# A change to a kernel

A Trainium2 kernel in raw Bass for eight cores. Each change is traced through the code before it is run; then its result is given, and at the end why.

## The inputs

From the reference program:

~~~python
kernel_name = 'mk_prb_d1_jaxref_1024_67bb10'
def setup_inputs(seed: int = 0):
    np.random.seed(seed)
    _w = jnp.asarray
    def _L0_attn_setup():
        import jax, jax.numpy as jnp
        import numpy as np
        DIM = 1024
        HEADS = 16
        HEAD_DIM = 64
        WINDOW = 64
        key = jax.random.key(seed)
        ks = jax.random.split(key, 9)
        s = lambda fan_in: 1.0 / np.sqrt(fan_in)
        x = jax.random.normal(ks[0], (2, 2048, DIM), dtype=jnp.float32)
        W1 = jax.random.uniform(ks[1], (DIM, DIM), jnp.float32, -s(DIM), s(DIM))
        b1 = jax.random.uniform(ks[2], (DIM,), jnp.float32, -s(DIM), s(DIM))
        W2 = jax.random.uniform(ks[3], (DIM, DIM), jnp.float32, -s(DIM), s(DIM))
        b2 = jax.random.uniform(ks[4], (DIM,), jnp.float32, -s(DIM), s(DIM))
        Wg = jax.random.uniform(ks[5], (3 * HEADS * HEAD_DIM, DIM), jnp.float32, -s(DIM), s(DIM))
        bg = jax.random.uniform(ks[6], (3 * HEADS * HEAD_DIM,), jnp.float32, -s(DIM), s(DIM))
        Wo = jax.random.uniform(ks[7], (DIM, HEADS * HEAD_DIM), jnp.float32, -s(HEADS * HEAD_DIM), s(HEADS * HEAD_DIM))
        bo = jax.random.uniform(ks[8], (DIM,), jnp.float32, -s(HEADS * HEAD_DIM), s(HEADS * HEAD_DIM))
        return {'x': x, 'W1': W1, 'b1': b1, 'W2': W2, 'b2': b2, 'Wg': Wg, 'bg': bg, 'Wo': Wo, 'bo': bo}
    _L0_attn_in = _L0_attn_setup()
    def _L0_ffn_setup():
        import jax, jax.numpy as jnp
        import numpy as np
        B, S, D, E, H, K = (4, 2048, 1024, 8, 4096, 2)
        EPS = 1e-06
        def _ln(x, scale, bias):
            m = jnp.mean(x, axis=-1, keepdims=True)
            v = jnp.mean(jnp.square(x - m), axis=-1, keepdims=True)
            return (x - m) * jax.lax.rsqrt(v + EPS) * scale + bias
        key = jax.random.key(seed)
        ks = jax.random.split(key, 4)
        s1 = 1.0 / np.sqrt(D)
        s2 = 1.0 / np.sqrt(H)
        return {'x': jax.random.normal(ks[0], (B, S, D), jnp.float32), 'router_ln_scale': jnp.ones((D,), jnp.float32), 'router_ln_bias': jnp.zeros((D,), jnp.float32), 'router_w': jax.random.normal(ks[1], (E, D), jnp.float32) * s1, 'router_b': jnp.zeros((E,), jnp.float32), 'expert_ln_scale': jnp.ones((E, D), jnp.float32), 'expert_ln_bias': jnp.zeros((E, D), jnp.float32), 'w1': jax.random.normal(ks[2], (E, H, D), jnp.float32) * s1, 'b1': jnp.zeros((E, H), jnp.float32), 'w2': jax.random.normal(ks[3], (E, D, H), jnp.float32) * s2, 'b2': jnp.zeros((E, D), jnp.float32)}
    _L0_ffn_in = _L0_ffn_setup()
    _d = {
        "L0_attn_x": _L0_attn_in["x"],
        "L0_attn_W1": _L0_attn_in["W1"],
        "L0_attn_b1": _L0_attn_in["b1"],
        "L0_attn_W2": _L0_attn_in["W2"],
        "L0_attn_b2": _L0_attn_in["b2"],
        "L0_attn_Wg": _L0_attn_in["Wg"],
        "L0_attn_bg": _L0_attn_in["bg"],
        "L0_attn_Wo": _L0_attn_in["Wo"],
        "L0_attn_bo": _L0_attn_in["bo"],
        "L0_ffn_router_ln_scale": _L0_ffn_in["router_ln_scale"],
        "L0_ffn_router_ln_bias": _L0_ffn_in["router_ln_bias"],
        "L0_ffn_router_w": _L0_ffn_in["router_w"],
        "L0_ffn_router_b": _L0_ffn_in["router_b"],
        "L0_ffn_expert_ln_scale": _L0_ffn_in["expert_ln_scale"],
        "L0_ffn_expert_ln_bias": _L0_ffn_in["expert_ln_bias"],
        "L0_ffn_w1": _L0_ffn_in["w1"],
        "L0_ffn_b1": _L0_ffn_in["b1"],
        "L0_ffn_w2": _L0_ffn_in["w2"],
        "L0_ffn_b2": _L0_ffn_in["b2"],
    }
    _x0 = _d["L0_attn_x"]
    _d["L0_attn_x"] = jax.random.normal(jax.random.fold_in(jax.random.key(seed), 1), (8, 4096, 1024), dtype=_x0.dtype)
    del _x0
    return _d
~~~

## The kernel

This version passes the check below. Parts that the changes do not touch are left out, as marked.

~~~python
import itertools
import numpy as np
import ml_dtypes
import concourse.bass as bass
import concourse.mybir as mybir
from concourse.bass_utils import run_bass_kernel_spmd
F32 = mybir.dt.float32
BF16 = mybir.dt.bfloat16
I32 = mybir.dt.int32
AF = mybir.ActivationFunctionType
ALU = mybir.AluOpType
AX = mybir.AxisListType
D = 1024
T = 4096
NE = 8
HID = 4096
DC = D // 128
TT = T // 128
NPAIR = 8
IB = T // 512
NBB = T // 512
BLK = 256
NPAIRB, NSING = 32, 7
NUNIT = 2 * NPAIRB + NSING
NSLOT = NUNIT * 128
SEQ = [u for j in range(NPAIRB) for u in [(2 * j, 2 * j + 1)] + ([(2 * NPAIRB + j // 4,)] if j % 4 == 3 and j // 4 < NSING else [])]
NBLK = len(SEQ)
UPTO = [0] + list(itertools.accumulate(len(u) for u in SEQ))
PARITY = [sum(len(SEQ[a]) for a in range(b % 2, b + 1, 2)) for b in range(NBLK)]
NCNT = T // 128
# ... lines 31 to 46 stand in the diff
LAG = 3
# ... lines 48 to 53 stand in the diff
        for ib in range(IB):
# ... lines 55 to 90 stand in the diff
    for k in range(1, n):
        order += [("first", k), ("second", k - 1)]
    return order + [("second", n - 1)]
C_PRI, C_E, C_THR, C_CNT = 0, NE, 2 * NE, 3 * NE
C_BLK = C_CNT + NCNT
C_P = C_BLK + NBLK * NE
C_TOK = C_P + 1
C_Q = C_TOK + TT
# ... lines 99 to 114 left out
def build_nc():
    nc = bass.Bass("TRN2", target_bir_lowering=False)
    def dram(name, shape, dtype, kind):
        return nc.dram_tensor(name, shape, dtype, kind=kind).ap()
# ... lines 119 to 127 left out
    wexp_h = dram("wexp", [NE * 4 * 128, 16384], F32, "ExternalInput")
# ... lines 129 to 132 left out
    wbf_h = dram("wbf_hbm", [NE * 4 * 128, 16384], BF16, "Internal")
# ... lines 134 to 136 left out
    sem = nc.alloc_semaphore
    s_cbf, s_cf, s_pp, s_rb, s_bgr = sem("s_cbf"), sem("s_cf"), sem("s_pp"), sem("s_rb"), sem("s_bgr")
    s_mlpw1, s_mlpw2 = [sem("s_mlpw10"), sem("s_mlpw11")], sem("s_mlpw2")
    s_x = [sem("s_x0"), sem("s_x1")]
    s_wot, s_bo = sem("s_wot"), sem("s_bo")
    s_wg = [sem(f"s_wg{i}") for i in range(3)]
    s_xr = [sem("s_xr0"), sem("s_xr1")]
    s_nst = [sem("s_nst0"), sem("s_nst1")]
    s_yst = [sem("s_yst0"), sem("s_yst1")]
    s_conv = [sem(f"s_conv{i}") for i in range(NCONV)]
    s_dve, s_act, s_pool = sem("s_dve"), sem("s_act"), sem("s_pool")
    s_const, s_stat, s_rstd, s_xn, s_nrm = sem("s_const"), sem("s_stat"), sem("s_rstd"), sem("s_xn"), sem("s_nrm")
    s_tr, s_xev, s_rmm = sem("s_tr"), sem("s_xev"), sem("s_rmm")
    s_rws, s_brw, s_cb, s_cbs = sem("s_rws"), sem("s_brw"), sem("s_cb"), sem("s_cbs")
    s_mm1, s_a1, s_mm2, s_a2 = sem("s_mm1"), sem("s_a1"), sem("s_mm2"), sem("s_a2")
    s_lgt, s_hot, s_pfx, s_gap, s_gexp, s_pay, s_widx = (
        sem("s_lgt"), sem("s_hot"), sem("s_pfx"), sem("s_gap"), sem("s_gexp"), sem("s_pay"), sem("s_widx"))
# ... lines 154 to 160 stand in the diff
    s_b2 = [sem("s_b20"), sem("s_b21")]
    s_yg, s_ysc = [sem("s_yg0"), sem("s_yg1")], [sem("s_ysc0"), sem("s_ysc1")]
    s_xtr, s_xe, s_m1, s_h, s_m2 = sem("s_xtr"), sem("s_xe"), sem("s_m1"), sem("s_h"), sem("s_m2")
    s_accb, s_acc = sem("s_accb"), sem("s_acc")
    top = [16512]
    def sb(name, shape, dtype):
        n = int(np.prod(shape[1:])) * (2 if dtype == BF16 else 4)
        t = nc.alloc_sbuf_tensor_at(name, shape, dtype, offset=top[0])
        top[0] += (n + 31) // 32 * 32
        return t
    cbf = sb("cbf", [128, 384], BF16)
    ident, upper, ones = cbf[:, 0:128], cbf[:, 128:256], cbf[:, 256:384]
    bgr = sb("bgr", [128, 24], F32)
    bgv = sb("bgv", [128, 8], BF16)
# ... lines 175 to 182 left out
    a2T = sb("a2T", [128, DC, T], BF16)
# ... lines 184 to 202 left out
    cb = sb("cb", [128, NE], F32)
    region2 = region1 + 65536
    assert top[0] <= region2
    top[0] = region1
    unorm = sb("unorm", [128, NPAIR, T], BF16)
    xb = sb("xb", [128, 2, 4, D], F32)
# ... lines 209 to 226 stand in the diff
    rt = [sb(f"rt{i}", [128, TT, NE], F32) for i in range(4)]
    hot1 = sb("hot1", [128, TT, NE], F32)
    hot2 = sb("hot2", [128, TT, NE], F32)
    hotb = sb("hotb", [128, TT, NE], BF16)
    rm = sb("rm", [128, TT, 8], F32)
    ne = sb("ne", [128, 16, NE], F32)
# ... lines 233 to 235 left out
    cmps = sb("cmps", [128, 2 * TT, 8], F32)
# ... lines 237 to 243 left out
    top[0] = region2 + 12288 + 16384
    wot_sb = sb("wot_sb", [128, DC, D], BF16)
    xr = sb("xr", [128, 2, D], F32)
    yt = sb("yt", [128, 2, D], F32)
    cvec2 = sb("cvec2", [1, D], BF16)
    bo_sb = yt[0:1, 0, :]
    assert top[0] <= region3
    top[0] = region0
# ... lines 252 to 256 left out
    assert top[0] <= region2 + 12288 + 16384
    top[0] = region2 + 12288 + 16384
    acc = sb("acc", [128, 2, 2, D], F32)
    top[0] = region3
    hT = sb("hT", [128, 2, 8, BLK], BF16)
    bank = nc.alloc_psum_tensor("bank", [128, 8, 512], F32)
# ... lines 263 to 271 stand in the diff
        return bass.IndirectOffsetOnAxis(ap=lists[:, c, 0:1].bitcast(I32), axis=0)
    def sync_program(sy):
        sy.dma_start(pp[:], pp_h[:]).then_inc(s_pp, 16)
        for bb in range(2):
            sy.dma_start(xb[:, bb, :, :], x_h[bb * 512:(bb + 1) * 512, :].rearrange(
                "(t p) d -> p t d", p=128)).then_inc(s_x[bb], 16)
            if bb == 0:
                sy.dma_start(cbf[:], cbf_h[:]).then_inc(s_cbf, 16)
                sy.dma_start(bgr[:], bg_h[:]).then_inc(s_bgr, 16)
                sy.dma_start(cf[:], cf_h[:]).then_inc(s_cf, 16)
                sy.dma_start(rbb[:], rb_h.broadcast_to([128, NE])).then_inc(s_rb, 16)
        for bb in range(NBB):
            par = bb % 2
            sy.wait_ge(s_nrm, bb + 1)
            if bb >= 2:
                sy.wait_ge(s_nst[par], 16 * (bb // 2))
            sy.dma_start(nrm_h[bb * 512:(bb + 1) * 512, :].rearrange("(t p) d -> p t d", p=128),
                         nrmbf[:, par, :, :]).then_inc(s_nst[par], 16)
            if bb + 2 < NBB:
                sy.wait_ge(s_x[par], 16 * (bb // 2 + 1))
                sy.dma_start(xb[:, par, :, :], x_h[(bb + 2) * 512:(bb + 3) * 512, :].rearrange(
                    "(t p) d -> p t d", p=128)).then_inc(s_x[par], 16)
        sy.wait_ge(s_fill, 1)
        sy.dma_start(slot_h.rearrange("(p c) k -> p c k", p=128), fill[:]).then_inc(s_fillst, 16)
# ... lines 296 to 307 stand in the diff
            if t + 2 < TT:
                sy.wait_ge(s_xr[par], 16 * (t // 2 + 1))
                sy.dma_start(xr[:, par, :], x_h[(t + 2) * 128:(t + 3) * 128, :]).then_inc(s_xr[par], 16)
        sy.wait_ge(s_yst[0], 16 * TT // 2)
        sy.wait_ge(s_yst[1], 16 * TT // 2)
    def gpsimd_program(g):
        n_pool = 0
        last_token, last_row = g.to_reg(T - 1), g.to_reg(NE * 512 - 1)
        def step(ins):
            nonlocal n_pool
            n_pool += 1
            ins.then_inc(s_pool, 1)
            g.wait_ge(s_pool, n_pool)
        def convert(i):
# ... lines 322 to 329 stand in the diff
        def projection_weights(pr, si):
            if pr:
                g.wait_ge(s_wg[si], 16 * pr)
            col = si * D + pr * 128
            g.dma_start(wgs[:, si, :, :], wgt_h[:, col:col + 128].rearrange(
                "(c p) n -> p c n", p=128)).then_inc(s_wg[si], 16)
        step(g.memset(mhalf[:], -0.5))
        for bb in range(NBB):
            par = bb % 2
            a, rs1, rs2, rr = (rst[:, par, :, i:i + 1] for i in range(4))
            var = mv[:, :, 1:2]
            half = mhalf[:].unsqueeze(2)
# ... lines 342 to 349 left out
            step(g.tensor_tensor(rs2, a, half, ALU.pow))
            g.tensor_tensor(rr, rs1, rs2, ALU.mult).then_inc(s_rstd, 1)
            if bb == 0:
                g.dma_start(w2ta[:], w2ta_h.rearrange("(c p) j -> p c j", p=128)).then_inc(s_mlpw2, 16)
            if bb == 2:
                for si in range(3):
                    projection_weights(0, si)
            if bb >= 4:
                convert(bb - 4)
        n_conv = 4
# ... lines 360 to 366 stand in the diff
                    n_conv += 1
                    if pr == 2 and n_scat < 2 * TT:
                        if n_scat == 0:
                            g.wait_ge(s_fillst, 16)
                            g.wait_ge(s_pay, 1)
                        for _ in range(8):
                            j, t = divmod(n_scat, TT)
# ... lines 374 to 378 left out
        g.wait_ge(s_S, PER * (NPAIR - 1))
        g.dma_start(wot_sb[:], wot_h.rearrange("(c p) d -> p c d", p=128)).then_inc(s_wot, 16)
        g.wait_ge(s_av, PER * (NPAIR - 1))
        g.dma_start(bo_sb, bo_h[:]).then_inc(s_bo, 16)
        for i in range(NCONV):
            g.wait_ge(s_conv[i], 16 * len(range(i, 64, NCONV)))
# ... lines 385 to 415 left out
        def sums_in(b):
            for ts, unit in enumerate(SEQ[b]):
                g.indirect_dma_start(
                    out=acc[:, b % 2, ts, :], out_offset=None, in_=y_h[:], in_offset=token(unit),
                    bounds_check=last_token, oob_is_err=False).then_inc(s_yg[b % 2], 16)
        def sums_out(b):
            g.wait_ge(s_acc, 2 * UPTO[b + 1])
            for ts, unit in enumerate(SEQ[b]):
                g.indirect_dma_start(
# ... lines 425 to 431 stand in the diff
        rows_in(0)
        rows_in(1)
        bias_in(0)
        g.wait_ge(s_grp, n_groups)
        weights(0, 2)
        weights(0, 3)
        g.wait_ge(s_yst[0], 16 * TT // 2)
        g.wait_ge(s_yst[1], 16 * TT // 2)
# ... lines 440 to 450 left out
    def tensor_program(t):
        t.wait_ge(s_brw, 1)
        t.matmul(bank[:, 7, 256:264], ones_f[:], brs[:], start=True, stop=True).then_inc(s_cb, 1)
        t.wait_ge(s_cbf, 16)
        def turn(bb):
            for i in range(4):
                tt = bb * 4 + i
                t.wait_ge(s_xn, tt + 1)
                if tt >= 2:
                    t.wait_ge(s_xev, tt - 1)
                for c in range(DC):
                    ins = t.transpose(bank_bf(tt % 2)[:, c * 128:(c + 1) * 128],
                                      xnbf[:, i, c * 128:(c + 1) * 128], ident)
                ins.then_inc(s_tr, 1)
# ... lines 465 to 467 left out
            for i in range(4):
                tt = bb * 4 + i
                t.wait_ge(s_xev, tt + 1)
                for kc in range(DC):
                    ins = t.matmul(bank[:, 7, tt * 8:tt * 8 + 8], xnst[:, bb % 2, kc, i * 128:(i + 1) * 128],
                                   rws[:, kc, :], start=(kc == 0), stop=(kc == DC - 1))
                ins.then_inc(s_rmm, 1)
        turn(0)
        for bb in range(NBB):
            for jc in range(DC):
                if bb == 0 and jc % 4 == 0:
                    t.wait_ge(s_mlpw1[jc // 4], 16)
                if bb == NBB - 1 and jc == 2:
                    t.wait_ge(s_xev, TT)
# ... lines 482 to 488 left out
                for kc in range(DC):
                    ins = t.matmul(bank[:, 2 + jc % 2, :], w1ta[:, kc, jc * 128:(jc + 1) * 128],
                                   xnst[:, bb % 2, kc, :], start=(kc == 0), stop=(kc == DC - 1))
                ins.then_inc(s_mm1, 1)
            if bb + 1 < NBB:
                turn(bb + 1)
# ... lines 495 to 497 left out
            for dc in range(DC):
                n = bb * DC + dc
                if n >= 3:
                    t.wait_ge(s_a2, n - 2)
                for jc in range(DC):
                    ins = t.matmul(bank[:, 4 + n % 3, :], w2ta[:, jc, dc * 128:(dc + 1) * 128], a1bf[:, jc, :],
# ... lines 504 to 598 stand in the diff
            if k >= LAG:
                values(k - LAG)
        t.wait_ge(s_ex, NSTEP)
        def turn_tokens(b, half):
            if b or half:
                t.wait_ge(s_xe, 2 * b + half)
            t.wait_ge(s_xg[b % 2], 16 * PARITY[b])
            for c in range(4):
                for ts in range(len(SEQ[b])):
                    kc = 4 * half + c
# ... lines 609 to 615 stand in the diff
            next(between)
# ... lines 617 to 623 stand in the diff
            nu = len(SEQ[b])
            if which == "first":
                t.wait_ge(s_w[q], 16 * (b + 1))
                if q == 0:
                    t.wait_ge(s_xe, 2 * (b + 1))
                for js in range(8):
# ... lines 630 to 632 left out
                    for kc in range(DC):
                        ins = t.matmul(bank[:, m % 3, (js % 2) * BLK:(js % 2) * BLK + 128 * nu],
                                       wq[q][:, kc * 1024 + js * 128:kc * 1024 + js * 128 + 128],
                                       xeT[:, b % 2, kc, 0:128 * nu], start=(kc == 0), stop=(kc == DC - 1))
                    ins.then_inc(s_m1, 1)
                if q in (1, 2) and b + 1 < NBLK:
                    turn_tokens(b + 1, q - 1)
            else:
                t.wait_ge(s_h, 8 * (k + 1))
                for ts in range(nu):
                    if q == 0 and b:
                        t.wait_ge(s_acc, 2 * UPTO[b - 1] + 2 * min(ts + 1, len(SEQ[b - 1])))
                    for js in range(8):
                        for dch in range(2):
                            ins = t.matmul(bank[:, 4 + 2 * ts + dch, :], hT[:, k % 2, js, ts * 128:(ts + 1) * 128],
                                           wq[q][:, 8192 + js * 1024 + dch * 512:8192 + js * 1024 + (dch + 1) * 512],
                                           start=(q == 0 and js == 0), stop=(q == 3 and js == 7))
                ins.then_inc(s_m2, 1)
    def scalar_program(sc):
        for bb in range(NBB):
            for jc in range(DC):
                if bb == 0 and jc == 0:
                    sc.wait_ge(s_pp, 16)
                sc.wait_ge(s_mm1, bb * DC + jc + 1)
                if jc == 0 and bb:
                    sc.wait_ge(s_mm2, DC * bb)
                sc.activation(a1bf[:, jc, :], bank[:, 2 + jc % 2, :], AF.Silu, bias=b1a[:, jc:jc + 1]).then_inc(s_a1, 1)
            for dc in range(DC):
                n = bb * DC + dc
                sc.wait_ge(s_mm2, n + 1)
                sc.activation(a2T[:, dc, bb * 512:(bb + 1) * 512], bank[:, 4 + n % 3, :],
                              AF.Identity, bias=b2a[:, dc:dc + 1]).then_inc(s_a2, 1)
        sc.wait_ge(s_gap, 1)
        sc.activation(rm[:, :, 4:5], rm[:, :, 3:4], AF.Exp).then_inc(s_gexp, 1)
        for k in range(NSTEP):
            n = sum(p[3] for p in steps[k][4])
            sc.wait_ge(s_S, k + 1)
            if k >= RING:
                sc.wait_ge(s_av, k - RING + 1)
# ... lines 672 to 678 stand in the diff
            if q == 0:
                sc.wait_ge(s_ep[b % 4], 16 * (b // 4 + 1))
            for js in range(8):
                n = k * 8 + js
                if js % 2 == 0:
                    sc.wait_ge(s_m1, n + 2)
                if js == 0 and k >= 2:
                    sc.wait_ge(s_m2, k - 1)
                sc.activation(hT[:, k % 2, js, 0:n_tok], bank[:, (n // 2) % 3, (js % 2) * BLK:(js % 2) * BLK + n_tok],
                              AF.Gelu, bias=epar[:, b % 4, q * 8 + js:q * 8 + js + 1]).then_inc(s_h, 1)
    def vector_program(v):
        done = 0
        def step(ins):
            nonlocal done
            done += 1
            ins.then_inc(s_dve, 1)
            v.wait_ge(s_dve, done)
# ... lines 696 to 698 left out
        v.tensor_tensor(rws[:], rw, rlns.unsqueeze(2).broadcast_to([128, DC, NE]), ALU.mult).then_inc(s_rws, 1)
        step(v.tensor_tensor(brw[:], rw, rlnb.unsqueeze(2).broadcast_to([128, DC, NE]), ALU.mult))
        v.reduce_sum(brs[:].unsqueeze(2), brw[:].rearrange("p c e -> p e c"), axis=AX.X).then_inc(s_brw, 1)
        def statistics(bb):
            v.wait_ge(s_x[bb % 2], 16 * (bb // 2 + 1))
            for i in range(4):
                for h in range(2):
                    ins = v.bn_stats(st[:, i, h, :], xb[:, bb % 2, i, h * 512:(h + 1) * 512])
            step(ins)
            for i in range(4):
                ins = v.bn_aggr(mv[:, i, :], st[:, i, :, :].rearrange("p h s -> p (h s)"))
            ins.then_inc(s_stat, 1)
        def normalize(bb):
            par = bb % 2
# ... lines 713 to 715 left out
            for i in range(4):
                v.tensor_scalar(xnbf[:, i, :], xb[:, par, i, :], mv[:, i, 0:1], rst[:, par, i, 1:2],
                                ALU.subtract, ALU.mult).then_inc(s_xn, 1)
            v.tensor_copy(r2[:, bb * 4:bb * 4 + 4], rst[:, par, :, 2])
            if bb >= 2:
                v.wait_ge(s_nst[par], 16 * (bb // 2))
            for i in range(4):
                ins = v.tensor_scalar(nrmbf[:, par, i, :], xb[:, par, i, :], mv[:, i, 0:1], rst[:, par, i, 3:4],
                                      ALU.subtract, ALU.mult)
            ins.then_inc(s_nrm, 1)
        def columns(bb):
            for i in range(4):
                tt = bb * 4 + i
                v.wait_ge(s_tr, tt + 1)
# ... lines 730 to 732 left out
                v.tensor_copy(xnst[:, bb % 2, :, i * 128:(i + 1) * 128],
                              bank_bf(tt % 2).rearrange("p (c t) -> p c t", c=DC)).then_inc(s_xev, 1)
# ... lines 735 to 737 left out
        v.tensor_tensor(cb[:], bank[:, 7, 256:264], rbb[:], ALU.add).then_inc(s_cbs, 1)
# ... lines 739 to 747 left out
        v.wait_ge(s_rmm, TT)
# ... lines 749 to 762 left out
        v.tensor_tensor(hotb[:], hot1[:], hot2[:], ALU.add).then_inc(s_hot, 1)
# ... lines 764 to 770 left out
        src, dst = 0, 1
        for d in (1, 2, 4, 8, 16):
            v.tensor_copy(rt[dst][:, 0:d, :], rt[src][:, 0:d, :])
            step(v.tensor_tensor(rt[dst][:, d:TT, :], rt[src][:, d:TT, :], rt[src][:, 0:TT - d, :], ALU.add))
            src, dst = dst, src
        total = rt[src]
        units, prs, odd, some, place, upto, first_p, tmp = (ne[:, i, :] for i in range(8))
        far, near, limit = (ne[:, i, :] for i in range(8, 11))
        iota = cf[:, C_E:C_E + NE]
        def running(dst, op, a, b):
            w = dst.shape[-1]
            chain = (dst, a, b, dst)
# ... lines 783 to 856 left out
        step(v.tensor_tensor(single, single, who, ALU.add))
# ... lines 858 to 860 left out
        v.tensor_scalar(eidx[:], eb[:], 128.0, cf[:, C_P:C_P + 1], ALU.mult, ALU.add)
        step(v.scalar_tensor_tensor(widf[:], eb[:].unsqueeze(2).broadcast_to([128, NBLK, 4]), 512.0,
                                    cf[:, C_Q:C_Q + 4].unsqueeze(1).broadcast_to([128, NBLK, 4]), ALU.mult, ALU.add))
        step(v.scalar_tensor_tensor(widf[:], same[:].unsqueeze(2).broadcast_to([128, NBLK, 4]), float(SKIP),
                                    widf[:], ALU.mult, ALU.add))
        v.tensor_copy(widx[:], widf[:]).then_inc(s_widx, 1)
# ... lines 867 to 909 stand in the diff
        for j in range(2):
            v.tensor_copy(pay[:, j, :, 0:1].bitcast(I32), cf[:, C_TOK:C_TOK + TT].unsqueeze(2))
# ... lines 912 to 960 stand in the diff
            v.wait_ge(s_xtr, 2 * b + half + 1)
            if b >= 2:
                v.wait_ge(s_m1, 32 * (b - 1))
            for c in range(4):
                kc = 4 * half + c
                n_tok = 128 * len(SEQ[b])
                ins = v.tensor_scalar(xeT[:, b % 2, kc, 0:n_tok], bank_bf(3)[:, c * 256:c * 256 + n_tok],
                                      epar[:, b % 4, 32 + kc:33 + kc], epar[:, b % 4, 40 + kc:41 + kc],
# ... lines 969 to 980 stand in the diff
                for half in range(2):
                    tokens_half(b + 1, half)
            par = b % 2
            v.wait_ge(s_yg[par], 16 * PARITY[b])
            v.wait_ge(s_b2[par], 16 * (b // 2 + 1))
            v.wait_ge(s_lists, 16)
            for ts, unit in enumerate(SEQ[b]):
                v.scalar_tensor_tensor(acc[:, par, ts, :], b2s[:, par, :], gate[:, unit, :], acc[:, par, ts, :],
                                       ALU.mult, ALU.add).then_inc(s_accb, 1)
            v.wait_ge(s_accb, UPTO[b + 1])
            v.wait_ge(s_m2, 4 * (b + 1))
            for ts, unit in enumerate(SEQ[b]):
                for dch in range(2):
                    v.scalar_tensor_tensor(acc[:, par, ts, dch * 512:(dch + 1) * 512], bank[:, 4 + 2 * ts + dch, :],
                                           gate[:, unit, :], acc[:, par, ts, dch * 512:(dch + 1) * 512],
                                           ALU.mult, ALU.add).then_inc(s_acc, 1)
# ... lines 997 to 1038 left out
~~~

## The check

Each version is built for the chip and then run in the instruction-level simulator with its race detector on. The run must end, and the outputs must be finite and agree with the reference within bounds. A version can fail by a data race, a semaphore race, a deadlock, NaN or inf, wrong values, a read of memory that it has not written, or a refusal by the build. The simulator fills memory that was never written with NaN and refuses most reads of bytes that still belong to an earlier tile.

## Change 1, to the kernel above

~~~diff
--- before.py
+++ after.py
@@ -31,16 +31,31 @@
 FAR = 16384
 SKIP = 1 << 20
 NCONV = 3
+def first_query(m):
+    return max(128 * m - 64, 0)
+def queries(m):
+    return 64 if m in (0, TT) else 128
+def tiles_of(ib):
+    return list(range(4 * ib, 4 * ib + 4)) + ([TT] if ib == IB - 1 else [])
+def piece(J, c0, ms):
+    tiles, c = [], c0
+    for m in ms:
+        tiles.append((m, c, queries(m), m == J))
+        c += queries(m)
+    return J, c0, first_query(ms[0]), c - c0, tiles
 def steps_of(ib):
     d = 4 * ib
-    side = [(d + 1, 0, 64, 448, (0, 128))]
-    if d + 4 < TT:
-        side.append((d + 4, 448, 448, 64, (0, 64)))
-    diagonal = [[(d, 0, 0, 512, (64, 64))], side, [(d + 2, 0, 192, 320, (0, 128)), (d + 3, 320, 320, 192, (0, 128))]]
-    out = [[(J, 0, 0, 512, None)] for J in range(d)]
+    four = tiles_of(ib)[0:4]
+    out = [[piece(J, 0, four)] for J in range(d)]
+    if ib == IB - 1:
+        for s in range(TT // 8):
+            out.insert(5 * s + 9, [piece(8 * s + i, 64 * i, [TT]) for i in range(8)])
+    diagonal = [[piece(d, 0, four)], [piece(d + 1, 0, four[1:]), piece(d + 3, 384, four[3:])], [piece(d + 2, 0, four[2:])]]
     for place, step in zip((2, 4, 6) if ib == 1 else (2, 5, 8), diagonal):
         out.insert(place, step)
     return out
+def has_mask(pieces):
+    return any(t[3] for p in pieces for t in p[4])
 LEN = [len(steps_of(ib)) for ib in range(IB)]
 PER = sum(LEN)
 NSTEP = NPAIR * PER
@@ -48,6 +63,7 @@
 RING = 4
 EVAC = 2
 NGRP = 24
+HE = 65
 def all_steps():
     out = []
     for pr in range(NPAIR):
@@ -55,36 +71,69 @@
             for i, pieces in enumerate(steps_of(ib)):
                 out.append((pr, ib, i, i == LEN[ib] - 1, pieces))
     return out
-NS_QK, NS_V, NS_EDGE = 216, 66, 1300
+NS_QK, NS_V, NS_EDGE = 216, 58, 1300
 WO_FROM = 24
+TAIL = 13
+def units(group):
+    kind, a, i = group
+    if kind == "qkv":
+        return (8, NS_QK) if i < 16 else (32, NS_V)
+    if kind == "turn":
+        return len(tiles_of(a % IB)), 60
+    return (8 if kind == "bo" else 9), NS_QK
 def filler():
-    plan, done = [], []
-    cost = [NS_QK] * 128 + [NS_V] * 256
-    ends = [8 * (i + 1) for i in range(16)] + [128 + 32 * (i + 1) for i in range(8)]
+    groups, plan, done = [("qkv", 0, i) for i in range(NGRP)], [], []
+    finished = len(groups)
+    due, left = [], 0
+    ends = list(itertools.accumulate(LEN))
     for pr in range(NPAIR):
         last = pr == NPAIR - 1
-        if last:
-            cost, ends = [NS_QK] * (16 + 9 * 2 * (TT - 4)), [8, 16] + [16 + 9 * (i + 1) for i in range(2 * (TT - 4))]
-        edges = [sum(LEN[:ib]) + LAG for ib in range(IB)]
-        first, until = (WO_FROM, PER + LAG) if last else (LAG, PER - 4)
+        todo = ([("bo", dch, 0) for dch in range(2)] + [("out", tt, dch) for tt in range(TT - 6) for dch in range(2)]
+                if last else [("qkv", pr + 1, i) for i in range(NGRP)])
+        edges = [e + LAG for e in [0] + ends[:-1]]
+        first, until = (WO_FROM, PER) if last else (LAG, PER - 4)
         edge = 0 if last else NS_EDGE
-        rate = (sum(cost) - edge * len(edges)) / (until - first)
-        budget, used, unit = 0.0, 0.0, 0
+        rate = (sum(n * c for n, c in map(units, todo)) - edge * len(edges)) / (until - first)
+        budget = 0.0
         for k in range(PER + (LAG if last else 0)):
+            now = 0
             if first <= k < until:
                 budget += rate
             if k in edges:
                 budget += edge
-            if k == until - 1:
-                budget = float(sum(cost))
-            begun = unit
-            while unit < len(cost) and used + cost[unit] <= budget + 1e-6:
-                used += cost[unit]
-                unit += 1
-            plan.append(unit - begun)
-            done.append(NGRP * (pr + 1) + sum(e <= unit for e in ends))
-        assert unit == len(cost)
-    return plan, done
+            for ib in range(IB):
+                if k == ends[ib] - 1 + LAG + 3:
+                    due.append(("turn", pr * IB + ib, 0))
+                if pr and k == ends[ib] - 1 + LAG + 3 - PER:
+                    due.append(("turn", (pr - 1) * IB + ib, 0))
+            while True:
+                if left == 0:
+                    if due:
+                        groups.append(due.pop(0))
+                        now += units(groups[-1])[0]
+                        finished += 1
+                        continue
+                    if not todo:
+                        break
+                    kind, tt, _ = todo[0]
+                    if kind == "out" and ("turn", pr * IB + (128 * tt + 191) // 512, 0) not in groups:
+                        break
+                    groups.append(todo.pop(0))
+                    left, cost = units(groups[-1])
+                if budget + 1e-6 < cost and k < until - 1:
+                    break
+                budget -= cost
+                left -= 1
+                now += 1
+                finished += left == 0
+            plan.append(now)
+            done.append(finished)
+        assert not todo and not left
+    n = len(groups)
+    groups += [("out", TT - 6, dch) for dch in range(2)] + due + [("turn", NPAIR * IB - 1, 0)]
+    groups += [("out", tt, dch) for tt in range(TT - 5, TT) for dch in range(2)]
+    assert len(groups) - n == TAIL and len(set(groups)) == len(groups)
+    return groups, plan, done
 def expert_order():
     n = NBLK * 4
     order = [("first", 0)]
@@ -154,7 +203,7 @@
     s_fill, s_fillst, s_scat, s_lists = sem("s_fill"), sem("s_fillst"), sem("s_scat"), sem("s_lists")
     s_onesv, s_grp, s_gev = sem("s_onesv"), sem("s_grp"), sem("s_gev")
     s_S, s_ex, s_mk, s_av = sem("s_S"), sem("s_ex"), sem("s_mk"), sem("s_av")
-    s_U, s_un = sem("s_U"), sem("s_un")
+    s_un = sem("s_un")
     s_w = [sem(f"s_w{q}") for q in range(4)]
     s_xg = [sem("s_xg0"), sem("s_xg1")]
     s_ep = [sem(f"s_ep{i}") for i in range(4)]
@@ -209,18 +258,19 @@
     xnbf = sb("xnbf", [128, 4, D], BF16)
     nrmbf = sb("nrmbf", [128, 2, 4, D], BF16)
     top[0] = region2
-    vaug1 = sb("vaug1", [128, TT, 192], BF16)
+    vaug1 = sb("vaug1", [128, TT, 2 * HE], BF16)
+    top[0] = region2 + 12288
     qT1 = sb("qT1", [128, T], BF16)
     kT1 = sb("kT1", [128, T], BF16)
     qT0 = sb("qT0", [128, T], BF16)
     kT0 = sb("kT0", [128, T], BF16)
-    vaug0 = sb("vaug0", [128, TT, 192], BF16)
+    vaug0 = sb("vaug0", [128, TT, 2 * HE], BF16)
+    top[0] = region2 + 2 * 12288 + 4 * 8192
     wgs = sb("wgs", [128, 3, DC, 128], BF16)
     region3 = top[0]
     pbuf = sb("pbuf", [128, RING, 2, 512], BF16)
-    uden = sb("uden", [128, 2, 512], F32)
-    den = sb("den", [128, 512], F32)
-    rden = sb("rden", [128, 16], F32)
+    rows = sb("rows", [128, 2, 5, 128], BF16)
+    rden = sb("rden", [128, 2, 5], F32)
     qT, kT, vaug = (qT0, qT1), (kT0, kT1), (vaug0, vaug1)
     top[0] = region2
     lg = sb("lg", [128, TT, NE], F32)
@@ -263,9 +313,12 @@
     def bank_bf(b):
         return bank[:, b, :].bitcast(BF16)
     steps = all_steps()
-    masked = list(itertools.accumulate(any(p[4] for p in s[4]) for s in steps))
-    plan, grouped = filler()
-    n_groups = NGRP * NPAIR + 2 + 2 * TT
+    masked = list(itertools.accumulate(has_mask(s[4]) for s in steps))
+    groups, plan, grouped = filler()
+    n_groups = len(groups)
+    upto_group = {g: n + 1 for n, g in enumerate(groups)}
+    def projected_upto(pr, i):
+        return upto_group["qkv", pr, i]
     order = expert_order()
     gate = lists[:, :, 1:2]
     def token(c):
@@ -296,12 +349,12 @@
         sy.wait_ge(s_scat, 16 * 2 * TT)
         sy.dma_start(lists[:], slot_h.rearrange("(c p) k -> p c k", p=128)).then_inc(s_lists, 16)
         sy.wait_ge(s_av, PER * (NPAIR - 1))
-        sy.wait_ge(s_grp, NGRP * NPAIR)
+        sy.wait_ge(s_grp, projected_upto(NPAIR - 1, NGRP - 1))
         for t in range(2):
             sy.dma_start(xr[:, t, :], x_h[t * 128:(t + 1) * 128, :]).then_inc(s_xr[t], 16)
         for t in range(TT):
             par = t % 2
-            sy.wait_ge(s_gev, NGRP * NPAIR + 2 + 2 * (t + 1))
+            sy.wait_ge(s_gev, upto_group["out", t, 1])
             if t >= 2:
                 sy.wait_ge(s_yst[par], 16 * (t // 2))
             sy.dma_start(y_h[t * 128:(t + 1) * 128, :], yt[:, par, :]).then_inc(s_yst[par], 16)
@@ -322,8 +375,8 @@
             if i >= NCONV:
                 g.wait_ge(s_conv[i % NCONV], 16 * (i // NCONV))
             rows = slice(i * 64, (i + 1) * 64)
-            g.dma_start(wbf_h[rows, :].rearrange("r (k n) -> (r k) n", n=2048),
-                        wexp_h[rows, :].rearrange("r (k n) -> (r k) n", n=2048)).then_inc(s_conv[i % NCONV], 16)
+            g.dma_start(wbf_h[rows, :].rearrange("r (k n) -> (r k) n", n=512),
+                        wexp_h[rows, :].rearrange("r (k n) -> (r k) n", n=512)).then_inc(s_conv[i % NCONV], 16)
         for half in range(2):
             cols = slice(half * 512, (half + 1) * 512)
             g.dma_start(w1ta[:, :, cols], w1ta_h[:, cols].rearrange("(c p) j -> p c j", p=128)).then_inc(s_mlpw1[half], 16)
@@ -360,7 +413,7 @@
         n_scat = 0
         for pr in range(1, NPAIR):
             for si in range(3):
-                g.wait_ge(s_grp, NGRP * (pr - 1) + 8 * (si + 1))
+                g.wait_ge(s_grp, projected_upto(pr - 1, 8 * si + 7))
                 projection_weights(pr, si)
                 for _ in range(3 if si or pr % 2 else 2):
                     convert(n_conv)
@@ -425,7 +478,7 @@
                     out=y_h[:], out_offset=token(unit), in_=acc[:, b % 2, ts, :], in_offset=None,
                     bounds_check=last_token, oob_is_err=False).then_inc(s_ysc[b % 2], 16)
             g.wait_ge(s_ysc[b % 2], 16 * PARITY[b])
-        g.wait_ge(s_grp, NGRP * NPAIR)
+        g.wait_ge(s_grp, projected_upto(NPAIR - 1, NGRP - 1))
         weights(0, 0)
         weights(0, 1)
         g.wait_ge(s_av, NSTEP)
@@ -504,95 +557,100 @@
                                    start=(jc == 0), stop=(jc == DC - 1))
                 ins.then_inc(s_mm2, 1)
         t.wait_ge(s_a2, NBB * DC)
-        def projection(pr):
-            for i in range(NGRP):
-                n = NGRP * pr + i
+        def group(n):
+            kind, a, i = groups[n]
+            b = 6 + n % 2
+            if kind == "qkv" and i % 8 == 0:
+                t.wait_ge(s_wg[i // 8], 16 * (a + 1))
+            if kind == "bo":
+                t.wait_ge(s_wot, 16)
+            if kind == "turn":
+                t.wait_ge(s_un, a + 1)
+            if kind == "out":
+                t.wait_ge(s_gev, upto_group["turn", IB * (NPAIR - 1) + min((128 * a + 191) // 512, IB - 1), 0])
+            if n >= 2:
+                t.wait_ge(s_gev, n - 1)
+            if kind == "qkv" and i < 16:
                 si, g = divmod(i, 8)
-                b = 6 + n % 2
-                if g == 0:
-                    t.wait_ge(s_wg[si], 16 * (pr + 1))
-                if n >= 2:
-                    t.wait_ge(s_gev, n - 1)
-                if si < 2:
+                for kc in range(DC):
+                    ins = t.matmul(bank[:, b, :], wgs[:, si, kc, :], a2T[:, kc, g * 512:(g + 1) * 512],
+                                   start=(kc == 0), stop=(kc == DC - 1))
+                    if kc == DC - 1:
+                        ins.then_inc(s_grp, 1)
+                    yield
+            elif kind == "qkv":
+                g = i - 16
+                for j in range(4):
                     for kc in range(DC):
-                        ins = t.matmul(bank[:, b, :], wgs[:, si, kc, :], a2T[:, kc, g * 512:(g + 1) * 512],
+                        ins = t.matmul(bank[:, b, j * 128:(j + 1) * 128],
+                                       a2T[:, kc, (4 * g + j) * 128:(4 * g + j + 1) * 128], wgs[:, 2, kc, :],
                                        start=(kc == 0), stop=(kc == DC - 1))
-                        if kc == DC - 1:
+                        if j == 3 and kc == DC - 1:
                             ins.then_inc(s_grp, 1)
                         yield
-                else:
-                    for j in range(4):
-                        for kc in range(DC):
-                            ins = t.matmul(bank[:, b, j * 128:(j + 1) * 128],
-                                           a2T[:, kc, (4 * g + j) * 128:(4 * g + j + 1) * 128], wgs[:, 2, kc, :],
-                                           start=(kc == 0), stop=(kc == DC - 1))
-                            if j == 3 and kc == DC - 1:
-                                ins.then_inc(s_grp, 1)
-                            yield
-        def output_projection():
-            t.wait_ge(s_wot, 16)
-            for dch in range(2):
-                n = NGRP * NPAIR + dch
-                t.wait_ge(s_gev, n - 1)
+            elif kind == "turn":
+                tiles = tiles_of(a % IB)
+                q0 = first_query(tiles[0])
+                for j, m in enumerate(tiles):
+                    c, w = first_query(m) - q0, queries(m)
+                    ins = t.transpose(bank_bf(b)[:, c:c + w], rows[0:w, a % 2, j, :], ident[0:w, 0:w])
+                    if m == tiles[-1]:
+                        ins.then_inc(s_grp, 1)
+                    yield
+            elif kind == "bo":
                 for c in range(DC):
-                    ins = t.matmul(bank[0:1, 6 + n % 2, :], bgv[:, c:c + 1], wot_sb[:, c, dch * 512:(dch + 1) * 512],
+                    ins = t.matmul(bank[0:1, b, :], bgv[:, c:c + 1], wot_sb[:, c, a * 512:(a + 1) * 512],
                                    start=(c == 0), stop=(c == DC - 1))
                     if c == DC - 1:
                         ins.then_inc(s_grp, 1)
                     yield
-            for tt in range(TT):
-                for dch in range(2):
-                    n = NGRP * NPAIR + 2 + 2 * tt + dch
-                    b = 6 + n % 2
-                    t.wait_ge(s_un, IB * (NPAIR - 1) + tt // 4 + 1)
-                    t.wait_ge(s_gev, n - 1)
-                    for pr in range(NPAIR):
-                        t.matmul(bank[:, b, :], unorm[:, pr, tt * 128:(tt + 1) * 128],
-                                 wot_sb[:, pr, dch * 512:(dch + 1) * 512], start=(pr == 0), stop=False)
-                        yield
-                    t.matmul(bank[:, b, :], ones[0:1, :], cvec2[0:1, dch * 512:(dch + 1) * 512],
-                             start=False, stop=True).then_inc(s_grp, 1)
+            else:
+                for pr in range(NPAIR):
+                    t.matmul(bank[:, b, :], unorm[:, pr, a * 128:(a + 1) * 128],
+                             wot_sb[:, pr, i * 512:(i + 1) * 512], start=(pr == 0), stop=False)
                     yield
+                t.matmul(bank[:, b, :], ones[0:1, :], cvec2[0:1, i * 512:(i + 1) * 512],
+                         start=False, stop=True).then_inc(s_grp, 1)
+                yield
         def scores(k):
             pr, ib, i, _, pieces = steps[k]
             if i == 0 and ib == 0:
-                t.wait_ge(s_gev, NGRP * pr + 16)
+                t.wait_ge(s_gev, projected_upto(pr, 15))
             if k >= 2:
                 t.wait_ge(s_ex, k - 1)
             for J, c0, q0, n, _ in pieces:
                 for h in range(2):
                     ins = t.matmul(bank[:, 2 * (k % 2) + h, c0:c0 + n],
                                    kT[pr % 2][h * 64:(h + 1) * 64, J * 128:(J + 1) * 128],
-                                   qT[pr % 2][h * 64:(h + 1) * 64, ib * 512 + q0:ib * 512 + q0 + n],
+                                   qT[pr % 2][h * 64:(h + 1) * 64, q0:q0 + n],
                                    start=True, stop=True, tile_position=(64 * h, 0))
             ins.then_inc(s_S, 1)
         def values(k):
             pr, ib, i, last, pieces = steps[k]
-            blk = pr * IB + ib
             t.wait_ge(s_ex, k + 1)
-            if any(p[4] for p in pieces):
+            if has_mask(pieces):
                 t.wait_ge(s_mk, masked[k])
             if i == 0:
                 if ib == 0:
-                    t.wait_ge(s_gev, NGRP * (pr + 1))
+                    t.wait_ge(s_gev, projected_upto(pr, 23))
                     t.wait_ge(s_onesv, pr % 2 + 1)
-                if blk:
-                    t.wait_ge(s_U, blk)
-            for h in range(2):
-                for j, (J, c0, q0, n, _) in enumerate(pieces):
-                    ins = t.matmul(bank[:, 4 + h, q0:q0 + n], vaug[pr % 2][:, J, h * 64:h * 64 + 128],
-                                   pbuf[:, k % RING, h, c0:c0 + n], start=(i == 0),
-                                   stop=(last and j == len(pieces) - 1))
+                if pr or ib:
+                    t.wait_ge(s_un, pr * IB + ib)
+            todo = [(J, tile) for J, _, _, _, tiles in pieces for tile in sorted(tiles, key=lambda x: -x[2])]
+            for j, (J, (m, c, w, _)) in enumerate(todo):
+                for h in range(2):
+                    ins = t.matmul(bank[0:w, 4 + h, (m - 4 * ib) * HE:(m - 4 * ib + 1) * HE], pbuf[:, k % RING, h, c:c + w],
+                                   vaug[pr % 2][:, J, h * HE:(h + 1) * HE], start=(i == 0 and j == 0),
+                                   stop=(last and j == len(todo) - 1))
             ins.then_inc(s_av, 1)
         t.wait_ge(s_hot, 1)
-        for _ in projection(0):
-            pass
+        for n in range(NGRP):
+            for _ in group(n):
+                pass
         t.wait_ge(s_widx, 1)
+        between = itertools.chain.from_iterable(group(n) for n in range(NGRP, n_groups))
         for k in range(NSTEP + LAG):
             if k < NSTEP:
-                if k % PER == 0:
-                    pr = k // PER
-                    between = projection(pr + 1) if pr + 1 < NPAIR else output_projection()
                 scores(k)
             for _ in range(plan[k]):
                 next(between)
@@ -609,7 +667,7 @@
                     ins = t.transpose(bank_bf(3)[:, c * 256 + ts * 128:c * 256 + ts * 128 + 128],
                                       xg[:, b % 2, ts, kc * 128:(kc + 1) * 128], ident)
             ins.then_inc(s_xtr, 1)
-        for _ in range(9 * 2 * 2):
+        for _ in range(9 * 2 + len(tiles_of(IB - 1)) + 9 * 2):
             next(between)
         turn_tokens(0, 0)
         for _ in range(9 * 2):
@@ -617,7 +675,7 @@
         turn_tokens(0, 1)
         for _ in between:
             pass
-        t.wait_ge(s_U, NPAIR * IB)
+        t.wait_ge(s_un, NPAIR * IB)
         t.wait_ge(s_gev, n_groups)
         for which, k in order:
             b, q = divmod(k, 4)
@@ -672,7 +730,6 @@
             sc.activation(pbuf[:, k % RING, :, 0:n], bank[:, 2 * (k % 2):2 * (k % 2) + 2, 0:n],
                           AF.Exp, scale=0.125).then_inc(s_ex, 1)
         sc.wait_ge(s_av, NSTEP)
-        sc.wait_ge(s_un, NPAIR * IB)
         for k in range(4 * NBLK):
             b, q = divmod(k, 4)
             n_tok = 128 * len(SEQ[b])
@@ -867,43 +924,45 @@
         v.wait_ge(s_nst[0], 16 * NBB // 2)
         v.wait_ge(s_nst[1], 16 * NBB // 2)
         v.wait_ge(s_tr, TT)
-        v.memset(vaug0[:, :, 64:128], 1.0).then_inc(s_onesv, 1)
-        def projected(n):
-            pr, i = divmod(n, NGRP)
+        v.memset(vaug0[:, :, HE - 1::HE], 1.0).then_inc(s_onesv, 1)
+        def grouped_out(n):
+            kind, a, i = groups[n]
             b = 6 + n % 2
             v.wait_ge(s_grp, n + 1)
-            if pr < NPAIR:
+            if kind == "qkv":
                 si, g = divmod(i, 8)
-                if pr >= 2 and g == 0:
-                    v.wait_ge(s_S, PER * (pr - 1))
-                    v.wait_ge(s_av, PER * (pr - 1))
+                if a >= 2 and g == 0:
+                    v.wait_ge(s_S, PER * (a - 1))
+                    v.wait_ge(s_av, PER * (a - 1))
                 if si < 2:
-                    dst = (qT, kT)[si][pr % 2]
-                    v.tensor_scalar(dst[:, g * 512:(g + 1) * 512], bank[:, b, :], bgr[:, si * 8 + pr:si * 8 + pr + 1],
+                    dst = (qT, kT)[si][a % 2]
+                    v.tensor_scalar(dst[:, g * 512:(g + 1) * 512], bank[:, b, :], bgr[:, si * 8 + a:si * 8 + a + 1],
                                     None, ALU.add).then_inc(s_gev, 1)
                 else:
                     v.tensor_copy(
-                        vaug[pr % 2][:, 4 * g:4 * g + 4, :].rearrange("p t (a d) -> p t a d", d=64)[:, :, 0:3:2, :],
+                        vaug[a % 2][:, 4 * g:4 * g + 4, :].rearrange("p t (a e) -> p t a e", e=HE)[:, :, :, 0:HE - 1],
                         bank[:, b, :].rearrange("p (t a d) -> p t a d", t=4, a=2)).then_inc(s_gev, 1)
-                return
-            i = n - NGRP * NPAIR
-            if i < 2:
+            elif kind == "turn":
+                pr, ib = divmod(a, IB)
+                tiles = tiles_of(ib)
+                q0, n_q = first_query(tiles[0]), sum(map(queries, tiles))
+                v.tensor_copy(unorm[:, pr, q0:q0 + n_q], bank_bf(b)[:, 0:n_q]).then_inc(s_gev, 1)
+            elif kind == "bo":
                 v.wait_ge(s_bo, 16)
-                v.tensor_add(cvec2[0:1, i * 512:(i + 1) * 512], bo_sb[:, i * 512:(i + 1) * 512],
+                v.tensor_add(cvec2[0:1, a * 512:(a + 1) * 512], bo_sb[:, a * 512:(a + 1) * 512],
                              bank[0:1, b, :]).then_inc(s_gev, 1)
-                return
-            tt, dch = divmod(i - 2, 2)
-            par = tt % 2
-            if dch == 0:
-                if tt == 0:
-                    v.wait_ge(s_gev, n)
-                v.wait_ge(s_xr[par], 16 * (tt // 2 + 1))
-                if tt >= 2:
-                    v.wait_ge(s_yst[par], 16 * (tt // 2))
-            v.tensor_tensor(yt[:, par, dch * 512:(dch + 1) * 512], bank[:, b, :], xr[:, par, dch * 512:(dch + 1) * 512],
-                            ALU.add).then_inc(s_gev, 1)
+            else:
+                par = a % 2
+                if i == 0:
+                    if a == 0:
+                        v.wait_ge(s_gev, n)
+                    v.wait_ge(s_xr[par], 16 * (a // 2 + 1))
+                    if a >= 2:
+                        v.wait_ge(s_yst[par], 16 * (a // 2))
+                v.tensor_tensor(yt[:, par, i * 512:(i + 1) * 512], bank[:, b, :], xr[:, par, i * 512:(i + 1) * 512],
+                                ALU.add).then_inc(s_gev, 1)
         for n in range(NGRP):
-            projected(n)
+            grouped_out(n)
         v.wait_ge(s_gexp, 1)
         step(v.tensor_scalar(rm[:, :, 5:6], rm[:, :, 4:5], 1.0, None, ALU.add))
         step(v.reciprocal(rm[:, :, 6:7], rm[:, :, 5:6]))
@@ -912,49 +971,39 @@
         v.tensor_copy(pay[:, 0, :, 1:2], rm[:, :, 6:7])
         v.tensor_tensor(pay[:, 1, :, 1:2], rm[:, :, 6:7], rm[:, :, 4:5], ALU.mult).then_inc(s_pay, 1)
         v.wait_ge(s_pay, 1)
-        v.memset(vaug1[:, :, 64:128], 1.0).then_inc(s_onesv, 1)
-        def normalize_sums(pr, ib):
-            blk = pr * IB + ib
-            v.transpose(den[0:64, :], uden[64:128, 0, :])
-            step(v.transpose(den[64:128, :], uden[0:64, 1, :]))
-            yield
-            step(v.reciprocal(rden[:], den[:].rearrange("p (b j) -> p b j", j=32)[:, :, 0]))
-            step(v.transpose(den[:].rearrange("p (b j) -> p b j", j=32), rden[:].unsqueeze(2).broadcast_to([128, 16, 32])))
-            yield
-            for h in range(2):
-                rows = slice(h * 64, (h + 1) * 64)
-                ins = v.tensor_tensor(unorm[rows, pr, ib * 512:(ib + 1) * 512], uden[rows, h, :], den[rows, :], ALU.mult)
+        v.memset(vaug1[:, :, HE - 1::HE], 1.0).then_inc(s_onesv, 1)
+        def normalize_sums(blk):
+            par, ib = blk % 2, blk % IB
+            if blk >= 2:
+                v.wait_ge(s_grp, upto_group["turn", blk - 2, 0])
+            sums = bank[:, 4:6, 0:5 * HE].rearrange("p h (t e) -> p h t e", e=HE)
+            parts = [(128, 1, 4), (64, 0, 1)] if ib == 0 else [(128, 0, 4), (64, 4, 5)] if ib == IB - 1 else [(128, 0, 4)]
+            for w, t0, t1 in parts:
+                ins = v.reciprocal(rden[0:w, :, t0:t1], sums[0:w, :, t0:t1, HE - 1])
+            step(ins)
+            for w, t0, t1 in parts:
+                ins = v.tensor_tensor(rows[0:w, par, t0:t1, :].rearrange("p t (h d) -> p h t d", h=2),
+                                      sums[0:w, :, t0:t1, 0:HE - 1],
+                                      rden[0:w, :, t0:t1].unsqueeze(3).broadcast_to([w, 2, t1 - t0, HE - 1]), ALU.mult)
             ins.then_inc(s_un, 1)
-            yield
         n_done = NGRP
-        sums = iter(())
-        for k in range(NSTEP):
-            pr, ib, i, last, pieces = steps[k]
-            if any(p[4] for p in pieces):
+        for k in range(NSTEP + EVAC):
+            if k < NSTEP and has_mask(steps[k][4]):
                 v.wait_ge(s_ex, k + 1)
-                for _, c0, _, _, (m0, w) in pieces:
-                    ins = v.tensor_tensor(pbuf[:, k % RING, :, c0:c0 + w], pbuf[:, k % RING, :, c0:c0 + w],
-                                          upper[:, m0:m0 + w].unsqueeze(1).broadcast_to([128, 2, w]), ALU.mult)
+                for _, c, w, is_masked in [tile for p in steps[k][4] for tile in p[4]]:
+                    if is_masked:
+                        ins = v.tensor_tensor(pbuf[:, k % RING, :, c:c + w], pbuf[:, k % RING, :, c:c + w],
+                                              upper[:, 128 - w:128].unsqueeze(1).broadcast_to([128, 2, w]), ALU.mult)
                 ins.then_inc(s_mk, 1)
-            while n_done < grouped[k + EVAC]:
-                projected(n_done)
+            if k >= EVAC and steps[k - EVAC][3]:
+                pr, ib = steps[k - EVAC][0:2]
+                v.wait_ge(s_av, k - EVAC + 1)
+                normalize_sums(pr * IB + ib)
+            while n_done < grouped[min(k + EVAC, len(grouped) - 1)]:
+                grouped_out(n_done)
                 n_done += 1
-            next(sums, None)
-            if last:
-                v.wait_ge(s_av, k + 1)
-                if k >= LEN[0]:
-                    v.wait_ge(s_un, pr * IB + ib)
-                step(v.tensor_copy(uden[:, 0, :], bank[:, 4, :]))
-                v.tensor_copy(uden[:, 1, :], bank[:, 5, :]).then_inc(s_U, 1)
-                v.wait_ge(s_U, pr * IB + ib + 1)
-                sums = normalize_sums(pr, ib)
-        while n_done < grouped[-1]:
-            projected(n_done)
-            n_done += 1
-        for _ in sums:
-            pass
-        while n_done < n_groups - 6:
-            projected(n_done)
+        while n_done < n_groups - 8:
+            grouped_out(n_done)
             n_done += 1
         def tokens_half(b, half):
             v.wait_ge(s_ep[b % 4], 16 * (b // 4 + 1))
@@ -969,12 +1018,12 @@
                                       ALU.mult, ALU.add)
             ins.then_inc(s_xe, 1)
         for half in range(2):
-            while n_done < n_groups - 4 + 2 * half:
-                projected(n_done)
+            while n_done < n_groups - 8 + 2 * half:
+                grouped_out(n_done)
                 n_done += 1
             tokens_half(0, half)
         while n_done < n_groups:
-            projected(n_done)
+            grouped_out(n_done)
             n_done += 1
         for b in range(NBLK):
             if b + 1 < NBLK:
~~~

### Trace

1. Hunks in order.
   - Schedule helpers: `steps_of` now yields pieces of query tiles, with key tiles J and query tiles m shifted by 64. The last block gets a fifth tile m=32 in four extra steps.
   - `filler` returns a `groups` list with kinds qkv, turn, bo, out. `NS_V`, `TAIL` and `HE` change.
   - Semaphores: `s_U` is removed.
   - SBUF: `vaug` becomes 130 wide; `uden` and `den` give way to `rows`, and `rden` is reshaped.
   - Group counts become `upto_group` lookups in the sync, gpsimd, tensor and vector programs. `convert` uses n=512.
   - Tensor: `group(n)` covers all kinds; `values` makes P stationary, writing banks 4/5 at 65 columns per tile; a transpose of `rows` goes to bank 6/7.
   - Scalar: the wait on `s_un` is dropped.
   - Vector: `grouped_out`, a new `normalize_sums`, a loop delayed by EVAC.

2. Tiles and mask. Tile m holds queries 128m-64 to 128m+63; m=0 holds 0 to 63 and m=32 holds 4032 to 4095. Pieces for ib=0: J=0 with 64+3·128=448 columns, then J=1 (384) plus J=3 at 384 (128), then J=2 (256). For ib=7: 28 full steps, four m=32 steps of 8·64=512, three diagonal steps, so 35. LEN is 3,7,11,15,19,23,27,35, PER = 140, ends are 3,10,21,36,55,78,105,140. The old mask `upper[:, 64:128]` on queries 0 to 63 becomes `upper[:, 128-w:128]` with w=64; for w=128 the former (0,128) mask is used. Each m meets every J up to min(m,31). This agrees.

3. PSUM for AV. Does `start=(i == 0 and j == 0)` cover all tiles? The Trainium skill says a first matmul clears the bank's bits over the quadrants written. The sort by `-x[2]` puts a 128-wide tile first (m=1 for ib=0), so all four quadrants are cleared. Other tiles use disjoint 65-column ranges, find bits clear and overwrite. Five tiles take 325 of 512 columns. The next block waits `t.wait_ge(s_un, pr * IB + ib)` before its clear. Closed.

4. `normalize_sums` operands. `sums[0:w, :, t0:t1, 64]` reads only written partitions: the 64-row tile is t=0 for ib=0 and t=4 for ib=7. The product has one PSUM input, with free patterns [2,n,64]. `step(ins)` orders `rden` before use. Could the next block overwrite `rden` early? Its `s_av` wait follows the tensor engine's `s_un` wait, so the previous reads have finished. `rows` has two slots, protected by `v.wait_ge(s_grp, upto_group["turn", blk - 2, 0])`. That protection needs turn blk-2 to be issued in time; step 6 tests it.

5. Memory. `vaug` takes 32·130·2 = 8320 bytes inside the kept 12288. `rows`, 2560 bytes, sits after `pbuf`, where `uden` was. `hT` takes 8192 bytes, exactly `pbuf`, so the dropped scalar `s_un` wait had protected nothing in `hT`. Ones are at columns 64 and 129, and V copies fill 0:64 of each 65. Closed.

6. When is a turn issued? Block end e (last local step) puts the turn in `due` at e+6, but the filler flushes `due` only under `if left == 0:`. How long may `left` stay positive? Take pr=1. The rate is (128·216+256·58-8·1300)/133, about 241. At k=3 the budget is 1541, giving 7 units; at k=4 the eighth. The loop then pops the next group at once, `left=8`, and breaks on budget 54. At k=5 turn (0,7) becomes due and must wait; one unit goes at k=5, and seven at k=6 with the edge of 1300. So the turn is issued at step 6. Vector needs it for ib=1 at local k=9+2=11. In time. Turn (1,0), due at 8, goes at step 13; ib=2 needs it at 22. In time.

7. The last pair, pr=7. At pr=6, k=135 forces the remaining `todo`, so `left` is 0 going in. At pr=7, k=0: no `due`, `todo[0]` is `("bo", 0, 0)`, so `groups.append(todo.pop(0))` and `left, cost` = 8, 216. The budget is 0.0, so the loop breaks with `left` = 8. Does any budget arrive before k=24? `first` is `WO_FROM` = 24, and `edge = 0 if last`, so none does. At k=5 `due` receives turn (6,7), which is block 55; at 8, block 56; at 15, block 57. Each meets `left` = 8, so plan is 0 for k=0 to 23. The rate is 484·216/116, about 901, so four units go at k=24 and four at k=25. Only then is `left` 0, and turn 55 is issued at local step 25, after bo 0.

8. What waits for turn 55? Vector at local k=11 runs `normalize_sums(57)` for ib=1, whose last step is 9. It executes `v.wait_ge(s_grp, upto_group["turn", 55, 0])`. That value counts bo 0 and turn 55, both issued at tensor steps 24 and 25. So vector stops there, with `s_un` at 57 (blocks 0 to 56 done; block 56 needed only turn 54, issued in pr=6).

9. Can tensor reach step 25 without it? At local step 13 it calls `values(10)`, the first step of ib=2. There `if pr or ib: t.wait_ge(s_un, pr * IB + ib)` asks for 58. The fifty-eighth increment comes from `normalize_sums(57)`, which has not run. Tensor therefore stops at step 13, twelve steps before turn 55. `between` is one in-order generator, and nothing else increments `s_grp`. Vector waits on tensor's `s_grp`, tensor on vector's `s_un`: a cycle on every timing.

10. Could an assertion in the filler stop the build earlier? At k=139 of pr=7 turns through ib=6 are in `groups`, so out tiles up to 25 ((128·25+191)//512 = 6) all go; `todo` is empty and `left` is 0. The tail is 2 + 1 + 10 = 13 with `due` empty, equal to `TAIL`. The asserts hold and the schedule is built as traced.

11. Remaining places. The tensor tail yields 18, 5, 18, then 18 before the rest; vector evacuates to n_groups-8, then -6, which matches. The turn copy reads 448, 512 or 576 bf16 columns, within a bank. `out` waits the turn covering query 128a+127. `convert` makes shorter runs of the same bytes. No earlier failure appears.

12. Weighing: the masks, PSUM groups and buffers close. The fault is the bo group opened at k=0 of the last pair with no budget until step 24; it holds back turn 55, on which normalization of block 57 depends, on which tensor step 13 depends. The cycle is certain, and earlier steps finish without fault. The forecast is a deadlock in the last head pair.

Verdict before the run: it deadlocks (chance of passing: 4 in 100).

### Result

The version deadlocked.

~~~text
DeadlockException: Deadlock detected!
simulate(): machine quiescent with 5 timeline(s) still parked — deadlock:
  Core 0: PE waits for DVE, DVE waits for PE.
  Core 0: PE is stuck at I-18165 (EventSemaphore, just before kernel.py:642): s_un (Sem161) is 57 and must be >= 58. DVE I-44340 (TensorTensor, kernel.py:985) would add 1, but comes 3 instructions after I-44337, where DVE is stuck; 6 more instructions would add to it.
  Core 0: DVE is stuck at I-44337 (EventSemaphore, just before kernel.py:982): s_grp (Sem155) is 247 and must be >= 249. PE I-18320 (Matmult, kernel.py:602) would add 1, but comes 155 instructions after I-18165, where PE is stuck; 74 more instructions would add to it.
  Core 0: SP is stuck at I-45631 (EventSemaphore, just before kernel.py:360): s_gev (Sem156) is 247 and must be >= 255. DVE I-44357 (TensorTensor, kernel.py:952) would add 1, but comes 20 instructions after I-44337, where DVE is stuck; 74 more instructions would add to it.
  Core 0: ACT is stuck at I-40133 (EventSemaphore, just before kernel.py:730): s_S (Sem157) is 994 and must be >= 995. PE I-18176 (Matmult, kernel.py:623) would add 1, but comes 11 instructions after I-18165, where PE is stuck; 125 more instructions would add to it.
  Core 0: PL is stuck at I-46249 (EventSemaphore, just before kernel.py:453): s_av (Sem160) is 990 and must be >= 1120. PE I-18173 (Matmult, kernel.py:642) would add 1, but comes 8 instructions after I-18165, where PE is stuck; 129 more instructions would add to it.
~~~

## Trying a fix

Steps 7 to 9 found this fault: `s_un` is 57 and must be 58 at PE, while DVE's `s_grp` is 247 and must be 249, the count of bo 0 and turn 55. The filler must open no group before it can afford that group's first unit.

~~~diff
--- before.py
+++ after.py
@@ -118,4 +118,6 @@
                     kind, tt, _ = todo[0]
                     if kind == "out" and ("turn", pr * IB + (128 * tt + 191) // 512, 0) not in groups:
+                        break
+                    if budget + 1e-6 < units(todo[0])[1] and k < until - 1:
                         break
                     groups.append(todo.pop(0))
~~~

With no group open at local steps 0 to 23 of the last pair, turns 55, 56 and 57 go out at 5, 8 and 15; vector needs turn 55 at 11. Later groups last only a few steps, so turns stay in time. At step 139 the guard is off, all of `todo` goes, and the tail is still 13. The remaining risk is a fault in the output projection or the expert phase, which the simulator has not yet reached. Chance of passing: 82 in 100.

The patched version passed the check.

By the code turn 55 now precedes bo 0, and the run ends with values within bounds; the patched version was not run on a chip. The patch cures the fault and leaves the budget per unit as it was. It bounds no delay: an open group of 8, 9 or 32 units can still hold back a due turn, and no assertion compares the two steps.

## Why change 1 failed

The deciding rule is in the code: PE takes `between` in order and holds at its waits, so mandatory work behind an unaffordable group waits with it. Before the change, DVE normalized from `uden` and `den` by itself, with no transpose on PE. The groups that DVE evacuated before it raised `s_U` at step k were those finished by PE step k + `EVAC`, that is k+2, and PE waits for that `s_U` only in `values(k + 1)`, at its step k+4, or, for the last block, after all of `between`, so that wait closed no cycle. A chip would hang likewise, since both engines hold at semaphore waits; not run.

The trace in hindsight. The forecast was right. Steps 6 to 9 decided it, and they hold: step 7 found the group opened on a budget of 0.0. `s_S` 994 (scores issued through local step 13) and `s_av` 990 (values done through local step 9) confirm where PE stood. Recounted: 484 units, rate about 901, ends 3 to 140, turns due at 5, 8 and 15, tail 13. The patched version settles the doubts of steps 3, 4, 5, 10 and 11 as far as the check reaches, since those lines stay in it.

To carry over. When a build-time filler schedules mandatory work only between groups, check whether it can open a group long before it has budget for that group's units. Compare the step where the mandatory work is then issued with the step whose wait needs it, in every pair, and first in the one with the longest budget gap.
